# A change to a kernel

A Trainium2 kernel in raw Bass. Each change is traced through the code before it is run; then its result is given, and at the end why.

## The kernel

This version passes the check below. Parts that the changes do not touch are left out, as marked.

~~~python
from contextlib import ExitStack
import concourse.bass as bass
from concourse import mybir
ALU = mybir.AluOpType
ACT = mybir.ActivationFunctionType
F32 = mybir.dt.float32
F32R = mybir.dt.float32r
BF16 = mybir.dt.bfloat16
I32 = mybir.dt.int32
U32 = mybir.dt.uint32
U8 = mybir.dt.uint8
AX = mybir.AxisListType
P = 128
GT = 512
ET = 256
PASSES = ((0, 0), (0, 1), (1, 0))
MASKED = -1e30
class Chain:
    def __init__(self, eng, sem):
        self.eng, self.sem, self.base, self.k = eng, sem, 0, 0
    def on(self, eng):
        self.eng = eng
        return self
    def link(self, ins):
        self.k += 1
        ins.then_inc(self.sem, 1)
        self.eng.wait_ge(self.sem, self.base + self.k)
def adaln_block(nc, d, out):
    T, D = d["x"].shape
    B = d["cond"].shape[0]
    S = T // B
    C = d["cond"].shape[1]
    NT, KC, G = T // P, D // P, T // GT
    TG = GT // P
    NB = NT // B
    E1, _, M1 = d["W1"].shape
    MC = M1 // P
# ... lines 38 to 40 left out
    E2, _, H2 = d["w_gate"].shape
# ... lines 42 to 46 left out
    QT = S // P
    with ExitStack() as ctx:
        def sem(name):
            return ctx.enter_context(nc.semaphore(name))
        def sb(name, shape, dt=F32):
            return ctx.enter_context(nc.sbuf_tensor(name, shape, dt))
        psum = ctx.enter_context(nc.psum_tensor("psum", [P, 8, GT], F32))
        ps = [psum[:, i, :] for i in range(8)]
        ident = sb("ident", [P, P])
        act_hi = sb("act_hi", [P, KC, T], F32R)
        act_lo = sb("act_lo", [P, KC, T], F32R)
        actT = (act_hi, act_lo)
# ... lines 59 to 62 left out
        y_rows = nc.dram_tensor("y_rows", [LONG, D], F32, kind="Internal").ap()
        top2 = sb("top2", [P, NT, 8])
        place = sb("place", [P, NT, 2], U32)
        tiles = sb("tiles", [P, 3, E1], I32)
        dve_chain = Chain(None, sem("dve_chain"))
        turned, hi_done, lo_done = sem("tr_turned"), sem("tr_hi"), sem("tr_lo")
# ... lines 69 to 103 stand in the diff
            chain.eng.wait_ge(act_ack, n_done)
            chain.link(chain.eng.reciprocal(tmp, tmp))
        def stage_gate1():
            def sem(name):
                gate_sems.append(nc.alloc_semaphore(name=name))
                return gate_sems[-1]
            loaded, tok_in, w_in = [sem(f"g1_xT{g}") for g in range(G)], sem("g1_x"), sem("g1_w")
            idn = sem("g1_ident")
            wready, asplit = sem("g1_wready"), sem("g1_split")
            sq, logit, cbias = sem("g1_sq"), sem("g1_logit"), sem("g1_cbias")
            filled, selected, ranked, placed, scattered = (sem(f"g1_{x}") for x in (
                "filled", "selected", "ranked", "placed", "scattered"))
            root_in, root, ein, eout = sem("g1_rootin"), sem("g1_root"), sem("g1_ein"), sem("g1_eout")
            with ExitStack() as st:
                def sbl(name, shape, dt=F32):
                    return st.enter_context(nc.sbuf_tensor(name, shape, dt))
                xT = sbl("g1_xTraw", [P, KC, T])
                xk = sbl("g1_xtok", [P, NT, D])
                junk = sbl("g1_junk", [P, D])
# ... lines 123 to 127 left out
                cT, cTb = sbl("g1_cT", [C, B]), sbl("g1_cTb", [C, B, P])
                ss, r = sbl("g1_ss", [P, NT]), sbl("g1_r", [P, NT])
                bb = sbl("g1_bias", [P, B, E1])
                z, w8 = sbl("g1_z", [P, NT, E1]), sbl("g1_w8", [P, NT, E1])
                mx, sm = sbl("g1_mx", [P, NT]), sbl("g1_sm", [P, NT])
                top = top2
# ... lines 134 to 162 left out
                def _(pool):
                    pool.memset(ident[:, :], 0.0).then_inc(idn, 1)
                    pool.wait_ge(idn, 1)
                    pool.affine_select(out=ident[:, :], in_=ident[:, :], compare_op=ALU.not_equal, fill=1.0,
                                       base=0, pattern=[[-1, P]], channel_multiplier=1).then_inc(idn, 1)
# ... lines 168 to 176 left out
                    pool.affine_select(out=tri[:, :], in_=tri[:, :], compare_op=ALU.is_gt, fill=0.0,
                                       base=0, pattern=[[1, P]], channel_multiplier=-1).then_inc(idn, 1)
                    pool.affine_select(out=tri8[:, :, :], in_=tri8[:, :, :], compare_op=ALU.is_gt, fill=0.0,
                                       base=0, pattern=[[1, E1], [-1, E1]], channel_multiplier=0).then_inc(idn, 1)
# ... lines 181 to 190 left out
                def _(act):
                    act.dma_start(xk[:, :, :], x_tok).then_inc(tok_in, 16)
                    act.wait_ge(tok_in, 16)
                    for i in range(NT):
                        if i:
                            act.wait_ge(sq, i)
                        act.activation(junk[:, :], xk[:, i, :], ACT.Square,
                                       accum_out=ss[:, i:i + 1]).then_inc(sq, 1)
# ... lines 199 to 310 left out
                def sbl(name, shape, dt=F32):
                    return st.enter_context(nc.sbuf_tensor(name, shape, dt))
# ... lines 313 to 480 left out
                    def hi(n, c):
                        h = (h1, h2)[c // (CP // 2)]
                        k = 2 * (c % (CP // 2))
                        dve.wait_ge(evac, (n + 1) * CH + 2 * c + 2)
                        dve.tensor_copy(h[0][:, k:k + 2, :], u[:, c, :, :]).then_inc(h_hi, 1)
# ... lines 486 to 513 left out
        def weights_split(dve, ch, pairs, done):
            for raw, hi, lo in pairs:
                ch.link(dve.tensor_copy(hi, raw))
                dve.tensor_tensor(lo, raw, hi, ALU.subtract).then_inc(done, 1)
        def norm_root(chain, req, var_ap, tmp, eps, scale=1.0):
            chain.eng.tensor_scalar(tmp, var_ap, scale, eps, ALU.mult, ALU.add).then_inc(req, 1)
# ... lines 520 to 531 left out
                def sbl(name, shape, dt=F32):
                    return st.enter_context(nc.sbuf_tensor(name, shape, dt))
# ... lines 534 to 580 left out
                def _(sp):
                    sp.dma_start(raw[:, :, :], d["Wqkv"].rearrange("(k p) n -> p k n", p=P)).then_inc(w_in, 16)
                    sp.dma_start(bq[:, :], d["bq_cols"]).then_inc(w_in, 16)
                    sp.dma_start(bkv[:, :], d["bqkv"][D:3 * D].partition_broadcast(P)).then_inc(w_in, 16)
                    for n, name in enumerate(("g1", "be1")):
                        sp.dma_start(gb[:, n, :], d[name].partition_broadcast(P)).then_inc(gin, 16)
                    for n, name in enumerate(("Wg", "Wu")):
                        sp.dma_start(ff_raw[n][:, :, :], d[name].rearrange("(k p) n -> p k n", p=P)).then_inc(ff_in[n], 16)
# ... lines 589 to 600 left out
                    def turn(kind, g):
                        pe.wait_ge((summed, normed)[kind == "r"], g + 1)
                        for k in range(KC):
                            bank = take((kind, g * KC + k))
                            for j in range(TG):
                                last = pe.transpose(bank[:, j * P:(j + 1) * P],
                                                    y[:, g * TG + j, k * P:(k + 1) * P], ident[:, :])
                            last.then_inc(turned, 1)
# ... lines 609 to 676 left out
                    def hi(n):
                        k, sl = split_at(n)
                        act.wait_ge(turned, n0 + n + 1)
                        act.activation(act_hi[:, k, sl], turned_bank(n), ACT.Copy).then_inc(hi_done, 1)
# ... lines 681 to 744 left out
                    def lo(n):
                        k, sl = split_at(n)
                        dve.wait_ge(hi_done, n0 + n + 1)
                        dve.tensor_tensor(act_lo[:, k, sl], turned_bank(n), act_hi[:, k, sl],
                                          ALU.subtract).then_inc(lo_done, 1)
# ... lines 750 to 801 left out
                    def norm(g):
                        norm_group(ch, y, g, mv, rstd, root, g + 1)
                        gain_group(ch, y, g, gb[:, 0, :], group_rows(gb[:, 1, :])).then_inc(normed, 1)
# ... lines 805 to 843 left out
        def group_rows(row):
            return row.unsqueeze(1).to_broadcast([P, TG, D])
# ... lines 846 to 858 left out
        def stage_feed_forward(raw, raw_in):
            d_in, wsp, gin, bin_, padded = (sem(f"ff_{x}") for x in ("din", "wsplit", "gin", "bin", "padded"))
            xin, biased, xbiased = [sem(f"ff_x{g}") for g in range(G)], sem("ff_biased"), sem("ff_xbiased")
            hps, sil, h32d, hhi, hsp = (sem(f"ff_{x}") for x in ("hps", "silu", "h32", "hhi", "hsplit"))
            ops, used, rreq, root, normed = (sem(f"ff_{x}") for x in ("ops", "used", "rreq", "root", "normed"))
            n0 = turns_done[0]
            turns_done[0] += KC * G
            with ExitStack() as st:
                def sbl(name, shape, dt=F32):
                    return st.enter_context(nc.sbuf_tensor(name, shape, dt))
# ... lines 869 to 940 left out
                    def hi(g):
                        sl = slice(g * GT, (g + 1) * GT)
                        for k in range(KC):
                            act.wait_ge(turned, n0 + g * KC + k + 1)
                            act.activation(act_hi[:, k, sl], ps[6 + k % 2], ACT.Copy).then_inc(hi_done, 1)
# ... lines 946 to 965 left out
                def _(pool):
# ... lines 967 to 969 left out
                    for s in range(NS):
# ... lines 971 to 974 left out
                        if m in (1, 3):
                            sl = slice(g * TG, (g + 1) * TG)
# ... lines 977 to 983 left out
                def _(dve):
# ... lines 985 to 1005 left out
                    def lo(g):
                        sl = slice(g * GT, (g + 1) * GT)
                        for k in range(KC):
                            dve.wait_ge(hi_done, n0 + g * KC + k + 1)
                            dve.tensor_tensor(act_lo[:, k, sl], ps[6 + k % 2], act_hi[:, k, sl],
                                              ALU.subtract).then_inc(lo_done, 1)
                    def add(g):
# ... lines 1013 to 1023 left out
                        sl = slice(g * TG, (g + 1) * TG)
                        norm_root(ch, rreq, mv[:, sl, 1], rstd[:, sl], 1e-5)
                    def gain(g):
                        dve.wait_ge(xbiased, g + 1)
                        gain_group(ch, y, g, gb[:, 0, :], xk[:, g * TG:(g + 1) * TG, :]).then_inc(normed, 1)
                    for s in range(NS):
# ... lines 1030 to 1035 left out
                        if g and m == 0:
                            if g >= 2:
                                lo(g - 2)
                            add(g - 1)
                            hidden(s)
                        if g and m == 3:
                            norm_group(ch, y, g - 1, mv, rstd, root, g)
                        if g and m == 4:
                            gain(g - 1)
                    lo(G - 2)
                    add(G - 1)
# ... lines 1047 to 1053 stand in the diff
            with ExitStack() as st:
                def sbl(name, shape, dt=F32):
                    return st.enter_context(nc.sbuf_tensor(name, shape, dt))
                raw = sbl("pj_raw", [P, 3, KC, D])
                w = [sbl(f"pj_w{h}", [P, 3, KC, D], F32R) for h in "hl"]
                m32 = sbl("pj_m32", [P, QT, S // 4], I32)
                m8 = m32[:, :, :].bitcast(U8)
                free = sbl("pj_free", [P, QT, QT])
# ... lines 1062 to 1067 left out
                def _(sp):
                    for n, name in enumerate(("WqT", "WkT", "WvT")):
                        sp.dma_start(raw[:, n, :, :], d[name].rearrange("(k p) n -> p k n", p=P)).then_inc(w_in, 16)
                    sp.dma_start(m32[:, :, :], d["mask"].rearrange("(q p) t -> p q t", p=P)).then_inc(m_in, 16)
                @block.gpsimd
                def _(pool):
                    pool.memset(one[:, :], 1.0).then_inc(cset, 1)
                    pool.iota(rank[:, :], pattern=[[1, QT]], base=0, channel_multiplier=0,
                              allow_small_or_imprecise_dtypes=True).then_inc(cset, 1)
                @block.tensor
                def _(pe):
                    u = 0
                    for n in range(2):
                        pe.wait_ge(wsp, n + 1)
# ... lines 1082 to 1103 left out
                def _(act):
                    for u in range(2 * KC * G):
                        m, g = u // G % KC, u % G
                        dst = (qp, kT)[u // (KC * G)][0]
                        act.wait_ge(qps, u + 1)
                        act.activation(dst[:, m, g * GT:(g + 1) * GT], ps[u % 4][:, :], ACT.Copy).then_inc(qhi, 1)
                    for i in range(NT):
                        act.wait_ge(vps, i + 1)
                        act.activation(v_tok[:, i, :], ps[4 + i % 3][:, 0:D], ACT.Copy).then_inc(vev, 1)
                @block.vector
                def _(dve):
# ... lines 1115 to 1118 left out
                    for u in range(2 * KC * G):
                        m, g = u // G % KC, u % G
                        hi, lo = (qp, kT)[u // (KC * G)]
                        sl = slice(g * GT, (g + 1) * GT)
                        dve.wait_ge(qhi, u + 1)
                        dve.tensor_tensor(lo[:, m, sl], ps[u % 4][:, :], hi[:, m, sl], ALU.subtract).then_inc(qlo, 1)
                    dve.wait_ge(m_in, 16)
                    dve.tensor_scalar(mbias[:, :, :], m8, MASKED, None, ALU.mult).then_inc(mready, 1)
# ... lines 1127 to 1139 left out
                    ch.link(dve.tensor_copy(n_live[:, :], nl[:, :]))
                    dve.wait_ge(cset, 2)
                    ch.link(dve.tensor_scalar(rb[:, :], lv[:, :], 1000.0, -900.0, ALU.mult, ALU.add))
                    ch.link(dve.tensor_tensor(rb[:, :], rb[:, :], rank[:, :], ALU.subtract))
                    ch.link(dve.max(srt[:, :], rb[:, :]))
                    ch.link(dve.tensor_scalar(srt[:, :], srt[:, :], -1.0, 100.0, ALU.mult, ALU.add))
                    ch.link(dve.tensor_scalar(rb[:, :], srt[:, :], float(QT), None, ALU.is_lt))
# ... lines 1147 to 1153 stand in the diff
             ptps, ptev, pvps, scaled, added, fin) = (sem(f"at_{x}") for x in names)
            with ExitStack() as st:
                def sbl(name, shape, dt=F32):
                    return st.enter_context(nc.sbuf_tensor(name, shape, dt))
                hm = sbl("at_hm", [P, HC])
                ones = sbl("at_ones", [P, HC])
                assert KC * T == B * KC * HC * P
                kb = [v[:, :, :].rearrange("p k t -> p (k t)").rearrange("p (b c h t) -> p b c h t", b=B, c=KC, h=HC)
                      for v in actT]
# ... lines 1163 to 1174 left out
                HB = GT // P
                SCALE = float(HD) ** -0.5
                scr = lambda s: psum[:, 2 * (s % 2):2 * (s % 2) + 2, :].rearrange("p b (h t) -> p (b h) t", t=P)
                ptb = psum[:, 4:6, :].rearrange("p b (h t) -> p (b h) t", t=P)
                at = lambda s: (s // NSTEP, (s % NSTEP) // KC, s % KC)
                hs = lambda c: slice(c * HC, (c + 1) * HC)
                def key_tile(eng, part, b, c, jt):
                    return eng.tensor_tensor(
# ... lines 1183 to 1188 stand in the diff
                    pe.nop().then_inc(ptps, 2)
                    def scores(j, s):
                        b, u, c = at(s)
                        step = j * NS + s
                        if s % NSTEP < KC:
                            pe.wait_ge(kb_hi, (j * B + b) * KC + c + 1)
                            pe.wait_ge(kb_lo, (j * B + b) * KC + c + 1)
# ... lines 1196 to 1252 left out
                def _(pool):
# ... lines 1254 to 1268 left out
                    def scale(j, s):
# ... lines 1270 to 1303 left out
                def _(dve):
# ... lines 1305 to 1317 left out
                    with dve.Fori(0, n) as j:
# ... lines 1319 to 1323 left out
                        for s in range(NS):
# ... lines 1325 to 1338 left out
                            dve.tensor_tensor(pn[:, s % 2, 0:NP].rearrange("p (h t) -> p h t", t=P), scr(s),
                                              mn[:, s % 2, :].unsqueeze(2).to_broadcast([P, HC, P]),
                                              ALU.subtract).then_inc(sub, 1)
# ... lines 1342 to 1344 left out
                    dve.reciprocal(rc[:, :, :], acc[:, :, :, :, HD].rearrange("p b u h -> p (b u) h")).then_inc(fin, 1)
                    dve.wait_ge(fin, 1)
                    for b in range(B):
                        last = dve.tensor_tensor(rc[:, b * QT:(b + 1) * QT, :], rc[:, b * QT:(b + 1) * QT, :],
                                                 pen[:, :].unsqueeze(2).to_broadcast([P, QT, NH]), ALU.add)
                    last.then_inc(fin, 1)
                    dve.wait_ge(fin, 2)
                    for i in range(B * QT):
# ... lines 1353 to 1489 stand in the diff
                        last = dve.max(top[:, i, :], sc[:, i, :])
                    ch.link(last)
# ... lines 1492 to 1534 stand in the diff
                                     d[name].rearrange("(c p) n -> p c n", p=P)).then_inc(win[0], 16)
                    o_tok = out.rearrange("(i p) d -> p i d", p=P)
                    for g in range(G):
                        sp.wait_ge(used, (E2 * G + g + 1) * TG + 4)
                        sp.dma_start(o_tok[:, g * TG:(g + 1) * TG, :], y[:, g * TG:(g + 1) * TG, :]).then_inc(stored, 16)
                    sp.wait_ge(stored, 16 * G)
                @block.tensor
                def _(pe):
                    def up(s, step, e):
                        par, g = (s // G) % 2, s % G
                        if g == 0:
                            pe.wait_ge(wsp, e + 1)
                        for v, (o, bank) in enumerate(((0, ps[s % 2]), (OU, ps[2 + s % 2]))):
                            pe.wait_ge((sil, h32d)[v], step + 1)
# ... lines 1549 to 1552 left out
                            last.then_inc(hps, 1)
                    def down(s, step):
                        par = (s // G) % 2
                        pe.wait_ge(hsp, step + 1)
                        for j in range(TG):
                            pe.wait_ge(used, step * TG + j + 1)
# ... lines 1559 to 1583 left out
                def _(act):
                    act.nop().then_inc(sil, 2)
                    def body(s, step, *_):
                        if s is None:
                            return
                        act.wait_ge(hps, 2 * step + 1)
                        act.wait_ge(h32d, step + 1)
                        act.activation(sl_sb[:, s % 2, :], ps[s % 2][:, :], ACT.Silu).then_inc(sil, 1)
                    hidden_steps(act, body)
                @block.gpsimd
                def _(pool):
                    def body(s, step, *_):
                        if s is None:
                            return
                        pool.wait_ge(hhi, step + 1)
                        pool.tensor_tensor(hh[1][:, s % HS, :], h32[:, s % 2, :], hh[0][:, s % HS, :],
                                           ALU.subtract).then_inc(hsp, 1)
                    hidden_steps(pool, body)
                @block.vector
                def _(dve):
                    dve.nop().then_inc(h32d, 2)
                    dve.nop().then_inc(used, 4)
                    def split(par, loads, ch):
                        dve.wait_ge(win[par], 48 * loads)
# ... lines 1608 to 1615 stand in the diff
                            dve.wait_ge(hps, 2 * step + 2)
                            if out_s is not None:
                                dve.wait_ge(hsp, step - 1)
                            dve.tensor_tensor(h32[:, s % 2, :], ps[2 + s % 2][:, :], sl_sb[:, s % 2, :],
                                              ALU.mult).then_inc(h32d, 1)
                            dve.wait_ge(h32d, step + 3)
                            dve.tensor_copy(hh[0][:, s % HS, :], h32[:, s % 2, :]).then_inc(hhi, 1)
                        if out_s is not None:
                            g = out_s % G
                            first = (step - LAG) * TG
                            for j in range(TG):
                                i = g * TG + j
                                dve.wait_ge(ops, first + j + 1)
                                dve.wait_ge(used, first + 1)
                                dve.scalar_tensor_tensor(out=y[:, i, :], in0=ps[4 + j][:, 0:D],
                                                         scalar=comb[:, i, bass.ds(2 * t + out_s // G, 1)],
                                                         in1=y[:, i, :], op0=ALU.mult, op1=ALU.add).then_inc(used, 1)
# ... lines 1633 to 1639 stand in the diff
        stage_experts1()
        qp = [sb(f"qp{h}", [P, KC, T], F32R) for h in "hl"]
        with ExitStack() as st:
            ff_raw = [st.enter_context(nc.sbuf_tensor(f"ff_raw{n}", [P, KC, F], F32)) for n in range(2)]
            ff_in = [sem(f"ff_in{n}") for n in range(2)]
# ... lines 1645 to 1650 stand in the diff
            kT = [sbm(f"kT{h}", [P, KC, T], F32R) for h in "hl"]
# ... lines 1652 to 1665 stand in the diff
    from concourse import mybir as mb
    from concourse.bass_utils import run_bass_kernel_spmd as run
    a = {k: np.asarray(v) for k, v in inputs.items()}
    x = a["x"]
    arrays = {
        "x": x.reshape(-1, x.shape[-1]), "xT": x.reshape(-1, x.shape[-1]).T,
        "cond": a["cond_256"], "condT": a["cond_256"].T, "mask": a["mask_SxS_bk1"].view(np.int32),
# ... lines 1673 to 1700 left out
~~~

## The check

Each version is built for the chip and then run in the instruction-level simulator with its race detector on. The run must end, and the outputs must be finite and agree with the reference within bounds. A version can fail by a data race, a semaphore race, a deadlock, NaN or inf, wrong values, a read of memory that it has not written, or a refusal by the build. The simulator fills memory that was never written with NaN and refuses most reads of bytes that still belong to an earlier tile. The race detector takes semaphore waits and drains, with what follows from them, as order. Queue order serves between TensorE's matmuls and transposes, except in the row-tile case below; on another engine it does not order a compute instruction's write after an earlier compute instruction's read, whatever the distance. It also counts as data races, when nothing orders them, two engines on one PSUM bank and 32-partition quadrant, reads included; two matmuls from different row tiles of one tiling mode into one bank and quadrant; and two Pool instructions in which different Q7 cores both read or both write the same 16 partitions, the cores being counted from each operand's start partition. A wait on an engine's compute instruction covers its earlier compute instructions. Most reads of SBUF or PSUM bytes last written under another tensor's name are refused, padding included.

## Change 1, to the kernel above

~~~diff
--- before.py
+++ after.py
@@ -69,35 +69,6 @@
         turns_done = [0]
         gate_sems = []
         x_tok = d["x"].rearrange("(i p) d -> p i d", p=P)
-        def transpose_stage(src):
-            n0 = turns_done[0]
-            turns_done[0] += KC * G
-            with nc.Block() as block:
-                @block.tensor
-                def _(pe):
-                    for u in range(KC * G):
-                        k, g = u % KC, u // KC
-                        if u >= 4:
-                            pe.wait_ge(lo_done, n0 + u - 3)
-                        for j in range(TG):
-                            t = pe.transpose(ps[u % 4][:, j * P:(j + 1) * P],
-                                             src[:, g * TG + j, k * P:(k + 1) * P], ident[:, :])
-                        t.then_inc(turned, 1)
-                @block.scalar
-                def _(act):
-                    for u in range(KC * G):
-                        k, g = u % KC, u // KC
-                        act.wait_ge(turned, n0 + u + 1)
-                        act.activation(act_hi[:, k, g * GT:(g + 1) * GT], ps[u % 4][:, :],
-                                       ACT.Copy).then_inc(hi_done, 1)
-                @block.vector
-                def _(dve):
-                    for u in range(KC * G):
-                        k, g = u % KC, u // KC
-                        sl = slice(g * GT, (g + 1) * GT)
-                        dve.wait_ge(hi_done, n0 + u + 1)
-                        dve.tensor_tensor(act_lo[:, k, sl], ps[u % 4][:, :], act_hi[:, k, sl],
-                                          ALU.subtract).then_inc(lo_done, 1)
         def norm_rows(chain, act_req, act_ack, n_done, var_ap, tmp, eps, scale=1.0):
             chain.link(chain.eng.tensor_scalar(tmp, var_ap, scale, eps, ALU.mult, ALU.add))
             chain.eng.tensor_copy(tmp, tmp).then_inc(act_req, 1)
@@ -1047,7 +1018,7 @@
                     norm_group(ch, y, G - 1, mv, rstd, root, G)
                     gain(G - 1)
                     lo(G - 1)
-        def stage_project(kT, v_tok, n_live, live_at, mbias, pen, onesb, identb):
+        def stage_project(kT, v_tok, n_live, live_at, mbias, pen, identb):
             w_in, wsp = sem("pj_win"), sem("pj_wsplit")
             qps, qhi, qlo, vps, vev = (sem(f"pj_{x}") for x in ("qps", "qhi", "qlo", "vps", "vev"))
             m_in, cnt_in, cnt_ps, mready, cset = (sem(f"pj_{x}") for x in ("min", "cntin", "cntps", "mready", "cset"))
@@ -1147,7 +1118,7 @@
                     ch.link(dve.tensor_tensor(srt[:, :], srt[:, :], rb[:, :], ALU.mult))
                     ch.link(dve.tensor_copy(live_at[:, :], srt[:, :]))
                     dve.wait_ge(mready, 1)
-        def stage_attention(kT, v_tok, n_live, live_at, mbias, pen, identb):
+        def stage_attention(kT, v_tok, n_live, live_at, mbias, pen, identb, load_ahead):
             names = ("init", "kbhi", "kblo", "vb", "mb", "sps", "red", "mnew", "diff", "moved", "sub", "pex",
                      "ptps", "ptev", "pvps", "scaled", "added", "fin")
             (init, kb_hi, kb_lo, vb_set, mb_set, sps, red, mnew, diff, moved, sub, pex,
@@ -1183,6 +1154,9 @@
                         kb[part][:, b, c, :, :],
                         kT[part][:, c, bass.ds(b * S + jt * P, P)].unsqueeze(1).to_broadcast([P, HC, P]),
                         hm[:, :].unsqueeze(2).to_broadcast([P, HC, P]), ALU.mult)
+                @block.sync
+                def _(sp):
+                    load_ahead(sp)
                 @block.tensor
                 def _(pe):
                     n = nc.tensor.value_load(n_live[0:1, 0:1], min_val=1, max_val=QT)
@@ -1353,137 +1327,175 @@
                         dve.tensor_tensor(v_tok[:, i, :].rearrange("p (h e) -> p h e", e=HD),
                                           acc[:, i // QT, i % QT, :, 0:HD],
                                           rc[:, i, :].unsqueeze(2).to_broadcast([P, NH, HD]), ALU.mult)
-        def stage_condition(xc, comb, E2):
-            names = ("win", "wsp", "cin", "sil", "csb", "mod", "ops", "used", "sq", "req", "ack")
-            w_in, wsp, cin, sil, csb, modp, ops, used, sq, req, ack = (sem(f"cd_{x}") for x in names)
+        def stage_condition(xc, comb, pre, loaded, e2_raw, e2_w, e2_in, e2_split):
+            raw, wc, cT, bc, rs, gw = pre
+            names = ("sil", "csb", "mod", "wsp", "ops", "copied", "sq", "rreq", "root", "normed", "sq2",
+                     "rturned", "rhi", "rlo", "gsq", "groot", "gnormed", "gps", "gsp", "lps", "zin", "zout", "root2")
+            (sil, csb, modp, wsp, ops, copied, sq, rreq, root, normed, sq2,
+             rturned, rhi, rlo, gsq, groot, gnormed, gps, gsp, lps, zin, zout, root2) = (sem(f"cd_{x}") for x in names)
+            n0 = turns_done[0]
+            turns_done[0] += KC * G
             with ExitStack() as st:
                 def sbl(name, shape, dt=F32):
                     return st.enter_context(nc.sbuf_tensor(name, shape, dt))
-                raw = sbl("cd_raw", [P, KC, D])
                 w = [sbl(f"cd_w{h}", [P, KC, D], F32R) for h in "hl"]
-                wc, cT = sbl("cd_wc", [C, 2 * D]), sbl("cd_cT", [C, B])
-                cb = sbl("cd_cb", [C, B, P])
-                bc, rs = sbl("cd_bc", [P, 2 * D]), sbl("cd_rs", [P, D])
-                mod = sbl("cd_mod", [P, B, 2 * D])
-                ss, r = sbl("cd_ss", [P, NT]), sbl("cd_r", [P, NT])
-                junk = sbl("cd_junk", [P, D])
+                cb, mod = sbl("cd_cb", [C, B, P]), sbl("cd_mod", [P, B, 2 * D])
+                ss, r, ss2 = sbl("cd_ss", [P, NT]), sbl("cd_r", [P, NT]), sbl("cd_ss2", [P, NT])
+                junk = sbl("cd_junk", [P, 2, 2, D])
+                gj, gn = sbl("cd_gj", [E2, D]), sbl("cd_gn", [E2, 1])
+                gT = [sbl(f"cd_gT{h}", [P, KC, E2], F32R) for h in "hl"]
+                z, sc, rep = sbl("cd_z", [P, NT, E2]), sbl("cd_sc", [P, NT, E2]), sbl("cd_rep", [P, NT, E2])
+                top, sm = sbl("cd_top", [P, NT, 8]), sbl("cd_sm", [P, NT])
                 block = st.enter_context(nc.Block())
-                @block.sync
-                def _(sp):
-                    sp.dma_start(raw[:, :, :], d["WoT"].rearrange("(k p) n -> p k n", p=P)).then_inc(w_in, 16)
-                    sp.dma_start(wc[:, :], d["WcT"]).then_inc(cin, 16)
-                    sp.dma_start(cT[:, :], d["condT"]).then_inc(cin, 16)
-                    sp.dma_start(bc[:, :], d["bc"].partition_broadcast(P)).then_inc(cin, 16)
-                    sp.dma_start(rs[:, :], d["rms_scale"].partition_broadcast(P)).then_inc(cin, 16)
+                tiles_of = lambda g: range(g * TG, (g + 1) * TG)
                 @block.tensor
                 def _(pe):
+                    def turn(g, first_bank, done, free, n):
+                        for k in range(KC):
+                            if g:
+                                pe.wait_ge(free, n + (g - 1) * KC + k + 1)
+                            for j in range(TG):
+                                last = pe.transpose(ps[first_bank + k % 2][:, j * P:(j + 1) * P],
+                                                    xc[:, g * TG + j, k * P:(k + 1) * P], ident[:, :])
+                            last.then_inc(done, 1)
+                    def product(g):
+                        pe.wait_ge(lo_done, n0 + (g + 1) * KC)
+                        for i in tiles_of(g):
+                            if i >= 2:
+                                pe.wait_ge(copied, i - 1)
+                            for n, (k, (a, b)) in enumerate((k, p) for k in range(KC) for p in PASSES):
+                                last = pe.matmul(ps[2 + i % 2][:, 0:D], actT[a][:, k, i * P:(i + 1) * P],
+                                                 w[b][:, k, :], start=n == 0, stop=n == 3 * KC - 1)
+                            last.then_inc(ops, 1)
+                    def logits(g):
+                        pe.wait_ge(rlo, (g + 1) * KC)
+                        for i in tiles_of(g):
+                            for n, (k, (a, b)) in enumerate((k, p) for k in range(KC) for p in PASSES):
+                                last = pe.matmul(ps[7][:, i * E2:(i + 1) * E2], actT[a][:, k, i * P:(i + 1) * P],
+                                                 gT[b][:, k, :], start=n == 0, stop=n == 3 * KC - 1)
+                        last.then_inc(lps, 1)
+                    def turn_result(g):
+                        pe.wait_ge(normed, g + 1)
+                        turn(g, 4, rturned, rlo, 0)
+                    turn(0, 0, turned, lo_done, n0)
                     pe.wait_ge(csb, 1)
                     for b in range(B):
-                        pe.matmul(ps[4 + b][:, :], cb[:, b, :], wc[:, :], start=True, stop=True).then_inc(modp, 1)
+                        pe.matmul(ps[6 + b], cb[:, b, :], wc[:, :], start=True, stop=True).then_inc(modp, 1)
                     pe.wait_ge(wsp, 1)
-                    for i in range(NT):
-                        if i >= 4:
-                            pe.wait_ge(used, i - 3)
-                        for n, (k, (a, b)) in enumerate((k, p) for k in range(KC) for p in PASSES):
-                            last = pe.matmul(ps[i % 4][:, 0:D], actT[a][:, k, i * P:(i + 1) * P],
-                                             w[b][:, k, :], start=n == 0, stop=n == 3 * KC - 1)
-                        last.then_inc(ops, 1)
+                    for g in range(G + 1):
+                        if g + 1 < G:
+                            turn(g + 1, 0, turned, lo_done, n0)
+                        if g < G:
+                            product(g)
+                        if g == 0:
+                            pe.wait_ge(gnormed, 1)
+                            pe.wait_ge(normed, 1)
+                            for k in range(KC):
+                                last = pe.transpose(ps[6][:, k * E2:(k + 1) * E2], gw[:, k * P:(k + 1) * P],
+                                                    ident[0:E2, 0:E2])
+                            last.then_inc(gps, 1)
+                            pe.wait_ge(gsp, 1)
+                        else:
+                            turn_result(g - 1)
+                            logits(g - 1)
                 @block.scalar
                 def _(act):
-                    act.wait_ge(cin, 64)
+                    def hi(g, banks, wait, done, n):
+                        sl = slice(g * GT, (g + 1) * GT)
+                        for k in range(KC):
+                            act.wait_ge(wait, n + g * KC + k + 1)
+                            act.activation(act_hi[:, k, sl], ps[banks + k % 2], ACT.Copy).then_inc(done, 1)
+                    def squares(g, ready, per, sums, done):
+                        for i in tiles_of(g):
+                            act.wait_ge(ready, i + 1 if per else g + 1)
+                            if i >= 2:
+                                act.wait_ge(done, i - 1)
+                            act.activation(junk[:, per, i % 2, :], xc[:, i, :], ACT.Square,
+                                           accum_out=sums[:, i:i + 1]).then_inc(done, 1)
+                    act.wait_ge(loaded, 16 * 6)
                     act.activation(cT[:, :], cT[:, :], ACT.Silu).then_inc(sil, 1)
-                    for i in range(NT):
-                        act.wait_ge(used, i + 1)
-                        if i:
-                            act.wait_ge(sq, i)
-                        act.activation(junk[:, :], xc[:, i, :], ACT.Square, accum_out=ss[:, i:i + 1]).then_inc(sq, 1)
-                    act.wait_ge(req, 1)
-                    act.activation(r[:, :], r[:, :], ACT.Sqrt).then_inc(ack, 1)
-                @block.vector
-                def _(dve):
-                    ch = dve_chain.on(dve)
-                    dve.wait_ge(sil, 1)
-                    dve.tensor_copy(cb[:, :, :], cT[:, :].unsqueeze(2).to_broadcast([C, B, P])).then_inc(csb, 1)
-                    dve.wait_ge(w_in, 16)
-                    weights_split(dve, ch, [(raw[:, :, :], w[0][:, :, :], w[1][:, :, :])], wsp)
-                    for b in range(B):
-                        dve.wait_ge(modp, b + 1)
-                        ch.link(dve.tensor_tensor(mod[:, b, :], ps[4 + b][:, :], bc[:, :], ALU.add))
-                        ch.link(dve.scalar_tensor_tensor(out=mod[:, b, D:2 * D], in0=mod[:, b, D:2 * D], scalar=1.0,
-                                                         in1=rs[:, :], op0=ALU.add, op1=ALU.mult))
-                    for i in range(NT):
-                        dve.wait_ge(ops, i + 1)
-                        dve.tensor_copy(xc[:, i, :], ps[i % 4][:, 0:D]).then_inc(used, 1)
-                    dve.wait_ge(used, NT)
-                    dve.wait_ge(sq, NT)
-                    norm_rows(ch, req, ack, 1, ss[:, :], r[:, :], 1e-6, 1.0 / D)
-                    for i in range(NT):
-                        last = dve.tensor_scalar(xc[:, i, :], xc[:, i, :], r[:, i:i + 1], None, ALU.mult)
-                    ch.link(last)
-                    for b in range(B):
-                        v = xc[:, b * NB:(b + 1) * NB, :]
-                        ch.link(dve.tensor_tensor(v, v, mod[:, b, D:2 * D].unsqueeze(1).to_broadcast([P, NB, D]), ALU.mult))
-                        ch.link(dve.tensor_tensor(v, v, mod[:, b, 0:D].unsqueeze(1).to_broadcast([P, NB, D]), ALU.add))
-        def stage_gate2(xc, comb):
-            names = ("gin", "sq", "gate_rows", "gps", "gsp", "lps", "ein", "eout", "isq", "iroot")
-            gin, sq, r1, gps, gsp, lps, ein, eout, isq, iroot = (sem(f"g2_{x}") for x in names)
-            with ExitStack() as st:
-                def sbl(name, shape, dt=F32):
-                    return st.enter_context(nc.sbuf_tensor(name, shape, dt))
-                gw, gj = sbl("g2_gw", [E2, D]), sbl("g2_gj", [E2, D])
-                gn = sbl("g2_gn", [E2, 1])
-                gT = [sbl(f"g2_gT{h}", [P, KC, E2], F32R) for h in "hl"]
-                ss, junk = sbl("g2_ss", [P, NT]), sbl("g2_junk", [P, D])
-                z, sc, rep = sbl("g2_z", [P, NT, E2]), sbl("g2_sc", [P, NT, E2]), sbl("g2_rep", [P, NT, E2])
-                top, sm = sbl("g2_top", [P, NT, 8]), sbl("g2_sm", [P, NT])
-                block = st.enter_context(nc.Block())
-                @block.sync
-                def _(sp):
-                    sp.dma_start(gw[:, :], d["gate_w"]).then_inc(gin, 16)
-                @block.scalar
-                def _(act):
-                    act.wait_ge(gin, 16)
-                    act.activation(gj[:, :], gw[:, :], ACT.Square, accum_out=gn[:, :]).then_inc(isq, 1)
-                    for i in range(NT):
-                        if i:
-                            act.wait_ge(sq, i)
-                        act.activation(junk[:, :], xc[:, i, :], ACT.Square, accum_out=ss[:, i:i + 1]).then_inc(sq, 1)
-                    act.wait_ge(isq, 1)
-                    act.activation(gn[:, :], gn[:, :], ACT.Sqrt).then_inc(iroot, 1)
-                    act.wait_ge(sq, NT)
-                    act.activation(ss[:, :], ss[:, :], ACT.Sqrt).then_inc(iroot, 1)
-                    act.wait_ge(ein, 1)
-                    act.activation(z[:, :, :], z[:, :, :], ACT.Exp, scale=-1.0).then_inc(eout, 1)
-                @block.tensor
-                def _(pe):
-                    pe.wait_ge(r1, 1)
-                    for k in range(KC):
-                        last = pe.transpose(ps[0][:, k * E2:(k + 1) * E2], gw[:, k * P:(k + 1) * P], ident[0:E2, 0:E2])
-                    last.then_inc(gps, 1)
-                    pe.wait_ge(gsp, 1)
-                    for i in range(NT):
-                        for n, (k, (a, b)) in enumerate((k, p) for k in range(KC) for p in PASSES):
-                            last = pe.matmul(ps[1][:, i * E2:(i + 1) * E2], actT[a][:, k, i * P:(i + 1) * P],
-                                             gT[b][:, k, :], start=n == 0, stop=n == 3 * KC - 1)
-                    last.then_inc(lps, 1)
+                    act.activation(gj[:, :], gw[:, :], ACT.Square, accum_out=gn[:, :]).then_inc(gsq, 1)
+                    hi(0, 0, turned, hi_done, n0)
+                    act.wait_ge(gsq, 1)
+                    act.activation(gn[:, :], gn[:, :], ACT.Sqrt).then_inc(groot, 1)
+                    for g in range(G + 1):
+                        if g + 1 < G:
+                            hi(g + 1, 0, turned, hi_done, n0)
+                        if g < G:
+                            squares(g, copied, 1, ss, sq)
+                            act.wait_ge(rreq, g + 1)
+                            sl = slice(g * TG, (g + 1) * TG)
+                            act.activation(r[:, sl], r[:, sl], ACT.Sqrt).then_inc(root, 1)
+                        if g:
+                            hi(g - 1, 4, rturned, rhi, 0)
+                            squares(g - 1, normed, 0, ss2, sq2)
+                    act.wait_ge(sq2, NT)
+                    act.activation(ss2[:, :], ss2[:, :], ACT.Sqrt).then_inc(root2, 1)
+                    act.wait_ge(zin, 1)
+                    act.activation(z[:, :, :], z[:, :, :], ACT.Exp, scale=-1.0).then_inc(zout, 1)
                 @block.vector
                 def _(dve):
                     ch = dve_chain.on(dve)
                     bc3 = lambda v: v.unsqueeze(2).to_broadcast([P, NT, E2])
-                    dve.wait_ge(iroot, 2)
+                    def lo(g, banks, wait, done, n):
+                        sl = slice(g * GT, (g + 1) * GT)
+                        for k in range(KC):
+                            dve.wait_ge(wait, n + g * KC + k + 1)
+                            dve.tensor_tensor(act_lo[:, k, sl], ps[banks + k % 2], act_hi[:, k, sl],
+                                              ALU.subtract).then_inc(done, 1)
+                    def norm(g):
+                        sl, b = slice(g * TG, (g + 1) * TG), g * TG // NB
+                        dve.wait_ge(root, g + 1)
+                        ch.link(dve.reciprocal(r[:, sl], r[:, sl]))
+                        for i in tiles_of(g):
+                            last = dve.scalar_tensor_tensor(out=xc[:, i, :], in0=xc[:, i, :], scalar=r[:, i:i + 1],
+                                                            in1=mod[:, b, D:2 * D], op0=ALU.mult, op1=ALU.mult)
+                        ch.link(last)
+                        dve.tensor_tensor(xc[:, sl, :], xc[:, sl, :], group_rows(mod[:, b, 0:D]), ALU.add).then_inc(normed, 1)
+                    dve.wait_ge(loaded, 16 * 6)
+                    dve.wait_ge(sil, 1)
+                    dve.tensor_copy(cb[:, :, :], cT[:, :].unsqueeze(2).to_broadcast([C, B, P])).then_inc(csb, 1)
+                    weights_split(dve, ch, [(raw[:, :, :], w[0][:, :, :], w[1][:, :, :])], wsp)
+                    lo(0, 0, hi_done, lo_done, n0)
+                    for b in range(B):
+                        dve.wait_ge(modp, b + 1)
+                        ch.link(dve.tensor_tensor(mod[:, b, :], ps[6 + b], bc[:, :], ALU.add))
+                        ch.link(dve.scalar_tensor_tensor(out=mod[:, b, D:2 * D], in0=mod[:, b, D:2 * D], scalar=1.0,
+                                                         in1=rs[:, :], op0=ALU.add, op1=ALU.mult))
+                    dve.wait_ge(groot, 1)
                     ch.link(dve.tensor_scalar(gn[:, :], gn[:, :], 1e-12, None, ALU.max))
                     ch.link(dve.reciprocal(gn[:, :], gn[:, :]))
-                    dve.tensor_scalar(gw[:, :], gw[:, :], gn[:, 0:1], None, ALU.mult).then_inc(r1, 1)
-                    dve.wait_ge(gps, 1)
-                    gsrc = ps[0][:, 0:KC * E2].rearrange("p (k e) -> p k e", k=KC)
-                    ch.link(dve.tensor_copy(gT[0][:, :, :], gsrc))
-                    dve.tensor_tensor(gT[1][:, :, :], gsrc, gT[0][:, :, :], ALU.subtract).then_inc(gsp, 1)
-                    ch.link(dve.tensor_scalar(ss[:, :], ss[:, :], 1e-12, None, ALU.max))
-                    ch.link(dve.reciprocal(ss[:, :], ss[:, :]))
-                    dve.wait_ge(lps, 1)
-                    dve.tensor_tensor(z[:, :, :], ps[1][:, 0:NT * E2].rearrange("p (i e) -> p i e", i=NT),
-                                      bc3(ss[:, :]), ALU.mult).then_inc(ein, 1)
-                    dve.wait_ge(eout, 1)
+                    dve.tensor_scalar(gw[:, :], gw[:, :], gn[:, 0:1], None, ALU.mult).then_inc(gnormed, 1)
+                    for g in range(G + 1):
+                        if g + 1 < G:
+                            lo(g + 1, 0, hi_done, lo_done, n0)
+                        if g < G:
+                            for i in tiles_of(g):
+                                dve.wait_ge(ops, i + 1)
+                                dve.tensor_copy(xc[:, i, :], ps[2 + i % 2][:, 0:D]).then_inc(copied, 1)
+                            dve.wait_ge(sq, (g + 1) * TG)
+                            norm_root(ch, rreq, ss[:, g * TG:(g + 1) * TG], r[:, g * TG:(g + 1) * TG], 1e-6, 1.0 / D)
+                        if g in (1, 2):
+                            dve.wait_ge(e2_in[g - 1], 48)
+                            ch.link(dve.tensor_copy(e2_w[g - 1][0][:, :], e2_raw[:, g - 1, :]))
+                            dve.tensor_tensor(e2_w[g - 1][1][:, :], e2_raw[:, g - 1, :], e2_w[g - 1][0][:, :],
+                                              ALU.subtract).then_inc(e2_split, 1)
+                        if g:
+                            lo(g - 1, 4, rhi, rlo, 0)
+                        if g < G:
+                            norm(g)
+                        if g == 0:
+                            dve.wait_ge(gps, 1)
+                            gsrc = ps[6][:, 0:KC * E2].rearrange("p (k e) -> p k e", k=KC)
+                            ch.link(dve.tensor_copy(gT[0][:, :, :], gsrc))
+                            dve.tensor_tensor(gT[1][:, :, :], gsrc, gT[0][:, :, :], ALU.subtract).then_inc(gsp, 1)
+                    dve.wait_ge(root2, 1)
+                    ch.link(dve.tensor_scalar(ss2[:, :], ss2[:, :], 1e-12, None, ALU.max))
+                    ch.link(dve.reciprocal(ss2[:, :], ss2[:, :]))
+                    dve.wait_ge(lps, G)
+                    dve.tensor_tensor(z[:, :, :], ps[7][:, 0:NT * E2].rearrange("p (i e) -> p i e", i=NT),
+                                      bc3(ss2[:, :]), ALU.mult).then_inc(zin, 1)
+                    dve.wait_ge(zout, 1)
                     ch.link(dve.tensor_scalar(z[:, :, :], z[:, :, :], 1.0, None, ALU.add))
                     ch.link(dve.reciprocal(sc[:, :, :], z[:, :, :]))
                     for i in range(NT):
@@ -1492,43 +1504,38 @@
                     for i in range(NT):
                         last = dve.match_replace(out=rep[:, i, :], in_to_replace=top[:, i, :],
                                                  in_values=sc[:, i, :], imm_value=-1.0)
+                    ch.link(last)
                     ch.link(dve.tensor_reduce(sm[:, :], top[:, :, :], AX.X, ALU.add))
                     ch.link(dve.reciprocal(sm[:, :], sm[:, :]))
                     ch.link(dve.tensor_scalar(rep[:, :, :], rep[:, :, :], 0.0, None, ALU.is_lt))
                     ch.link(dve.tensor_tensor(sc[:, :, :], sc[:, :, :], rep[:, :, :], ALU.mult))
                     dve.memset(comb[:, :, E2:E2 + 1], 1.0)
                     ch.link(dve.tensor_tensor(comb[:, :, 0:E2], sc[:, :, :], bc3(sm[:, :]), ALU.mult))
-        def stage_experts2(comb):
-            names = ("wsp", "dve", "hps", "sil", "h32", "hhi", "hsp", "ops", "used", "out")
-            win = [sem(f"e2_win{n}") for n in range(2)]
-            wsp, dch, hps, sil, h32d, hhi, hsp, ops, used, stored = (sem(f"e2_{x}") for x in names)
+        OU, OD, NW2 = KC * H2, 2 * KC * H2, 2 * KC * H2 + D
+        def load_expert2(sp, raw, win, e, slot):
+            for name, o, c, n in (("w_gate", 0, KC, H2), ("w_up", OU, KC, H2), ("w_down", OD, 1, D)):
+                src = d[name].rearrange("e (c p) n -> p e c n", p=P)[:, bass.ds(e, 1), :, :]
+                sp.dma_start(raw[:, slot, o:o + c * n].rearrange("p (a c n) -> p a c n", a=1, c=c),
+                             src).then_inc(win[slot], 16)
+        def stage_experts2(comb, raw, w, win, wsp):
+            names = ("dve", "hps", "sil", "h32", "hhi", "hsp", "ops", "used", "out")
+            dch, hps, sil, h32d, hhi, hsp, ops, used, stored = (sem(f"e2_{x}") for x in names)
             LAG = 2
             NE = E2 + 1
-            NW = 2 * KC * H2 + D
-            OU, OD = KC * H2, 2 * KC * H2
             SP_ = 2 * G
             HS = 4
             with ExitStack() as st:
                 def sbl(name, shape, dt=F32):
                     return st.enter_context(nc.sbuf_tensor(name, shape, dt))
-                raw = sbl("e2_raw", [P, 2, NW])
-                w = [[sbl(f"e2_w{p}{h}", [P, NW], F32R) for h in "hl"] for p in range(2)]
                 sl_sb, h32 = sbl("e2_silusb", [P, 2, GT]), sbl("e2_h32sb", [P, 2, GT])
                 hh = [sbl(f"e2_h{h}", [P, HS, GT], F32R) for h in "hl"]
                 block = st.enter_context(nc.Block())
                 @block.sync
                 def _(sp):
-                    def load(e, slot):
-                        for name, o, c, n in (("w_gate", 0, KC, H2), ("w_up", OU, KC, H2), ("w_down", OD, 1, D)):
-                            src = d[name].rearrange("e (c p) n -> p e c n", p=P)[:, bass.ds(e, 1), :, :]
-                            sp.dma_start(raw[:, slot, o:o + c * n].rearrange("p (a c n) -> p a c n", a=1, c=c),
-                                         src).then_inc(win[slot], 16)
-                    load(0, 0)
-                    load(1, 1)
                     with sp.Fori(1, E2 // 2) as t:
                         for slot in range(2):
                             sp.wait_ge(wsp, 2 * t - 1 + slot)
-                            load(2 * t + slot, slot)
+                            load_expert2(sp, raw, win, 2 * t + slot, slot)
                     sp.wait_ge(wsp, E2 - 1)
                     for name, o, c, n in (("sw_gate", 0, KC, H2), ("sw_up", OU, KC, H2), ("sw_down", OD, 1, D)):
                         sp.dma_start(raw[:, 0, o:o + c * n].rearrange("p (c n) -> p c n", c=c),
@@ -1608,8 +1615,6 @@
                         ch.link(dve.tensor_copy(w[par][0][:, :], raw[:, par, :]))
                         dve.tensor_tensor(w[par][1][:, :], raw[:, par, :], w[par][0][:, :], ALU.subtract).then_inc(wsp, 1)
                     chains = [Chain(dve, dch), Chain(dve, sem("e2_dve2"))]
-                    for par in range(2):
-                        split(par, 1, chains[par])
                     def body(s, step, out_s, t, last_turn):
                         if s is not None:
                             dve.wait_ge(sil, step + 3)
@@ -1633,7 +1638,7 @@
                             if g == G - 1 and s is not None:
                                 par = out_s // G
                                 if not (last_turn and par):
-                                    chains[par].base, chains[par].k = t + 1, 0
+                                    chains[par].base, chains[par].k = t, 0
                                     split(par, t + 2, chains[par])
                     hidden_steps(dve, body)
         stage_gate1()
@@ -1645,6 +1650,20 @@
             stage_linear_attention(qp, ff_raw, ff_in)
             stage_feed_forward(ff_raw, ff_in)
         v_tok = sb("v_tok", [P, NT, D])
+        pre = (sb("cd_raw", [P, KC, D]), sb("cd_wc", [C, 2 * D]), sb("cd_cT", [C, B]), sb("cd_bc", [P, 2 * D]),
+               sb("cd_rs", [P, D]), sb("cd_gw", [E2, D]))
+        e2_raw = sb("e2_raw", [P, 2, NW2])
+        pre_in, e2_in, e2_split = sem("cd_loaded"), [sem(f"e2_in{n}") for n in range(2)], sem("e2_split")
+        def load_ahead(sp):
+            raw, wc, cT, bc, rs, gw = pre
+            sp.dma_start(cT[:, :], d["condT"]).then_inc(pre_in, 16)
+            sp.dma_start(gw[:, :], d["gate_w"]).then_inc(pre_in, 16)
+            sp.dma_start(raw[:, :, :], d["WoT"].rearrange("(k p) n -> p k n", p=P)).then_inc(pre_in, 16)
+            sp.dma_start(wc[:, :], d["WcT"]).then_inc(pre_in, 16)
+            sp.dma_start(bc[:, :], d["bc"].partition_broadcast(P)).then_inc(pre_in, 16)
+            sp.dma_start(rs[:, :], d["rms_scale"].partition_broadcast(P)).then_inc(pre_in, 16)
+            for slot in range(2):
+                load_expert2(sp, e2_raw, e2_in, slot, slot)
         with ExitStack() as st:
             def sbm(name, shape, dt=F32):
                 return st.enter_context(nc.sbuf_tensor(name, shape, dt))
@@ -1652,14 +1671,12 @@
             mbias = sbm("mbias", [P, QT, S], BF16)
             n_live, live_at = sbm("n_live", [P, 1], I32), sbm("live_at", [P, 8], I32)
             pen, identb = sbm("pen", [P, QT]), sbm("identb", [P, P], BF16)
-            stage_project(kT, v_tok, n_live, live_at, mbias, pen, None, identb)
-            stage_attention(kT, v_tok, n_live, live_at, mbias, pen, identb)
-        transpose_stage(v_tok)
+            stage_project(kT, v_tok, n_live, live_at, mbias, pen, identb)
+            stage_attention(kT, v_tok, n_live, live_at, mbias, pen, identb, load_ahead)
         comb = sb("comb", [P, NT, E2 + 1])
-        stage_condition(v_tok, comb, E2)
-        transpose_stage(v_tok)
-        stage_gate2(v_tok, comb)
-        stage_experts2(comb)
+        e2_w = [[sb(f"e2_w{p}{h}", [P, NW2], F32R) for h in "hl"] for p in range(2)]
+        stage_condition(v_tok, comb, pre, pre_in, e2_raw, e2_w, e2_in, e2_split)
+        stage_experts2(comb, e2_raw, e2_w, e2_in, e2_split)
 def kernel(**inputs):
     import numpy as np
     import concourse.bacc as bacc
~~~

### Trace

**Step 1, hunks in order.**
1. `transpose_stage` is removed (banks 0–3; `turned`, `hi_done`, `lo_done`).
2. `stage_project` loses `onesb`; the caller loses the matching `None`.
3. `stage_attention` takes `load_ahead` and gains a sync body.
4. `stage_condition` absorbs both transposes and `stage_gate2`: banks 0/1 turn, 2/3 product, 4/5 result turn, 6/7 modulation, then 6 gate weights and 7 logits; 23 semaphores.
5. `ch.link(last)` is added after `match_replace`.
6. `load_expert2` is hoisted; `stage_experts2` receives `raw, w, win, wsp`.
7. The initial `split` calls go; the chain base changes from `t + 1` to `t`.
8. `pre`, `e2_raw`, `e2_w` become outer tensors; `load_ahead` is defined.

**Step 2, sizes.** `cb` by `wc[C, 2*D]` fills a 512-column bank, so D=256 and KC=2. `ps[6 + b]` needs B=2. G is not printed; `live_at [P, 8]` and `dve.max` on QT columns suggest QT=8, T=2048, G=4, NT=16, NB=8, TG=4. The trips below use these.

**Step 3, names and counts.** The 23 names unpack in the same order (11, then 12). The expert names are nine on both sides. `cd_raw` and `e2_raw` are each allocated once now, the local ones being deleted. `OU, OD, NW2` are set in the enclosing function before any stage is called. Semaphores grow by about three.

**Step 4, loads.** `load_ahead` issues six DMAs on `pre_in`: 96 in total, and both ACT and DVE wait `16 * 6`, the full sum. The Trainium skill's page on DMA says only the full count proves landing; no partial threshold is used here. Each expert slot receives 3×16=48 on its own semaphore, and DVE waits 48 before reading. These bytes are written under the names that are later read. The destinations outlive the attention block, so its end frees none of them.

**Step 5, start of the condition block.** PE `turn(0, 0, ...)` has no free-wait at g=0; banks 0/1 belonged to the previous block. ACT waits `loaded`, does Silu, squares `gw`, then `hi(0)`. DVE waits `sil`, makes `cb`, splits weights, does `lo(0)`, then waits `modp`. PE waits `csb` and writes banks 6 and 7. Could PE stall on `wsp` while DVE waits for `modp`? The modulation matmuls precede `pe.wait_ge(wsp, 1)`, and the split precedes the `modp` wait. No cycle here.

**Step 6, g=0.** PE: `turn(1)` waits `lo_done >= n0+1`, then `n0+2`; `product(0)` waits `n0+2`. Tiles 0, 1 use banks 2, 3; tile 2 waits `copied >= 1`, tile 3 waits 2. DVE runs `lo(1)` first, needing ACT `hi(1)`, needing `turn(1)`, which PE issues before the product. DVE then copies four tiles, waits `sq >= 4`, raises `rreq` to 1; ACT takes the root; `norm(0)` raises `normed` to 1. PE meanwhile waits `gnormed` 1 and `normed` 1, turns the gate weights into bank 6, and waits `gsp`; DVE reaches `gps` after `norm(0)`. The trip ends.

**Step 7, g=1, a middle trip, and g=4.** PE: `turn(2)` waits `lo_done` n0+3, n0+4; `product(1)`; `turn_result(0)`; `logits(0)` waits `rlo >= 2`. ACT: `hi(2)`, squares 4–7, `rreq >= 2`, root, then `hi(0, 4)`, then result squares. DVE: `lo(2)`, copies, `sq >= 8`, `rreq`, expert split, `lo(0, 4)`, `norm(1)`. Does `lo(0, 4)` before `norm(1)` block? It needs `rhi`, hence `rturned`, whose PE wait is `normed >= 1`, already met. At g=4 PE runs only `turn_result(3)` with `normed >= 4` from `norm(3)`, then `logits(3)`. All counts are reached.

**Step 8, reused activations.** Result `hi(0, 4)` overwrites `act_hi` group 0. Has `product(0)` read it? ACT waits `rturned`, raised by PE after that product, so the wait covers the earlier matmuls. DVE's old reads of that slice precede `normed`, on which PE waited. `act_lo` is rewritten after `rhi`, which follows the same chain. `logits(0)` then waits `rlo >= 2`, so no stale half is used.

**Step 9, in-place `xc`.** `tensor_copy(xc[:, i, :])` waits `ops >= i+1`; the turn that read the tile precedes the product on PE. ACT squares wait `copied >= i+1`. `norm` writes after `root >= g+1`, behind ACT's squares. The scalar form reads linked `r`; `ch.link(last)` precedes the add, and the second squares wait `normed`. `junk` has two slots per set, and `done >= i-1` proves tile i−2 finished.

**Step 10, banks.** Bank k of 0/1 is rewritten in `turn(g+1)` only after `lo_done` for its previous reader; DVE `lo` itself waits `hi_done`, so ACT and DVE never overlap there. Banks 4/5 repeat this with `rlo`. Banks 2/3 depend on `copied`. Bank 7 holds modulation for b=1, read before `gnormed`, then logits columns; DVE reads it after `lps >= G`. In `logits`, `start` clears bits over the whole bank, as the Trainium skill's PSUM page says, but each tile's group finishes before the next opens, leaving earlier data intact. Bank 6's transposes follow `gnormed`, after DVE's modulation reads.

**Step 11, small operands.** `gn` is rooted after `gsq`, processed after `groot`; `gw` is scaled after the square that read it. `ss2` is rooted after `sq2 >= NT`, read after `root2`. `z` goes through `zin` and `zout`. Every new PSUM operand is on PE, ACT or DVE, and each DVE instruction has at most one tensor from PSUM.

**Step 12, experts.** The two condition splits (g=1, 2) leave `e2_split` at 2, exactly what the removed splits left on `wsp`. SP at t=1 waits 1 and 2 before refilling slots 0 and 1. The chain semaphores now start at 0: for t=0 the link raises one to 1 and waits `t + 1 = 1`; for t=1, 2 and 2. Would the old base have hung? Yes, by one; the new base matches. `split(par, t + 2, ...)` waits 96 on `win`, being 48 early plus 48 from SP.

**Step 13, space.** About 8 KiB of `pre`, plus `e2_raw` (6 KiB if H2=128), now lives through projection and attention. Attention's own tensors are largely unseen, so no total can be formed. The condition stage's additions are small.

**Step 14, forecast.** No fault appears in the printed lines. The riskiest new access is the in-place overwrite of `act_hi`, closed by `act.wait_ge(wait, n + g * KC + k + 1)` on `rturned`. The remaining doubt is SBUF space during attention. A pass is expected.

Verdict before the run: it passes the check (chance of passing: 79 in 100).

### Result

The version passed the check.

## Why change 1 passed

A near version deadlocked:

~~~text
DeadlockException: Deadlock detected!
simulate(): machine quiescent with 13 timeline(s) still parked — deadlock:
  Core 0: DVE waits for an instruction of its own.
  The program has branches, so an instruction said to be still to come may never run.
  Core 0: DVE is stuck at I-10515 (TensorTensor, kernel.py:1616): e2_dve (Sem233) is 1 and must be >= 2. DVE I-10513 (TensorCopy, kernel.py:1615) adds 1 on each pass of its loop, and DVE is stuck in that loop at I-10515; 1 more instruction would add to it.
[cut]
~~~

From that version to this one:

~~~diff
--- before.py
+++ after.py
@@ -1639,5 +1639,5 @@
                                 par = out_s // G
                                 if not (last_turn and par):
-                                    chains[par].base, chains[par].k = t + 1, 0
+                                    chains[par].base, chains[par].k = t, 0
                                     split(par, t + 2, chains[par])
                     hidden_steps(dve, body)
~~~

The easiest place to break is the chain base in the expert loop. Before the change, the early `split(par, 1, chains[par])` calls raised each expert chain semaphore to 1, so the first pass in the loop raised it to 2, and `base = t + 1` gave a wait for `t + 2 = 2`. The change removes those calls. The first two weight splits now run in `stage_condition`, and their links use `dve_chain`, so each expert chain semaphore enters the loop at 0. The first `ch.link(dve.tensor_copy(w[par][0][:, :], raw[:, par, :]))` raises it to 1. `chains[par].base, chains[par].k = t, 0` makes `Chain.link` wait for `t + 1 = 1`, which that copy meets.

The near version kept `t + 1`. Its message says "e2_dve (Sem233) is 1 and must be >= 2", with DVE I-10515 stuck behind the copy I-10513. Only a later instruction of the same engine could add the missing count, so DVE waits for itself. The deciding rule comes from `Chain.link`: the wait value is `base + k`, so it must equal the increments already issued.

The other counts moved consistently: `e2_split` reaches 2 through the condition splits, and `win` reaches 48 per slot early. `split(par, t + 2, ...)` therefore still waits for 96 at t=0.

On a chip. No chip run of this version is shown, and a pass in the simulator leaves that open.

The trace in hindsight. Step 12 decided it: it recounted the chain from 0 and found that the old base would have hung by one, as the near run shows. False in step 2: "`ps[6 + b]` needs B=2"; with eight banks the index only requires B of at most 2. G=4 there is a guess, since with QT=8 it needs B=2, and the trips of steps 6 and 7 use it. QT=8 is not a guess: the printed lines combine `rank[:, :]` with QT columns, `rb[:, :]`, `srt[:, :]` and the eight columns of `live_at[:, :]` element by element. Step 12 takes the first t as 0 from the unprinted `hidden_steps`; the old count of 2 and the message support it. The pass settles step 13's doubt about space in the build.

To carry over. When a change takes the first uses of a counted chain, made ahead of a loop, off that chain, recount the semaphore's value at loop entry and check that the base of each later wait falls by the same number.
